# A change to a kernel

A Trainium2 kernel in raw Bass. Each change is traced through the code before it is run; then its result is given, and at the end why.

## The inputs

From the reference program:

~~~python
kernel_name = 'mk_macaron_d1_jaxref_r4_f77b80'
~~~

The reference program's inputs, by name, type and shape:

~~~text
L0_attn_x: float32 [2, 4096, 256]
L0_attn_Wq: float32 [256, 256]
L0_attn_bq: float32 [256]
L0_attn_Wk: float32 [256, 256]
L0_attn_bk: float32 [256]
L0_attn_Wv: float32 [256, 256]
L0_attn_bv: float32 [256]
L0_attn_Wo: float32 [256, 256]
L0_attn_bo: float32 [256]
L0_ffn_mix_kernel: float32 [3, 256]
L0_ffn_W1: float32 [9, 256, 64]
L0_ffn_b1: float32 [9, 64]
L0_ffn_W2: float32 [9, 64, 256]
L0_ffn_b2: float32 [9, 256]
L0_ffn_Wo1: float32 [256, 64]
L0_ffn_bo1: float32 [64]
L0_ffn_Wo2: float32 [64, 9]
L0_ffn_bo2: float32 [9]
L0_ffn_gamma: float32 [256]
L0_ffn_beta: float32 [256]
~~~

## The kernel

This version passes the check below. Parts that the changes do not touch are left out, as marked.

~~~python
import concourse.bass as bass
from concourse import mybir
from contextlib import ExitStack
F32 = mybir.dt.float32
F16 = mybir.dt.float16
BF16 = mybir.dt.bfloat16
ALU = mybir.AluOpType
ACT = mybir.ActivationFunctionType
AX = mybir.AxisListType
P = 128
B, S, D = 2, 4096, 256
NP, DM = 9, 64
DC = D // P
TT = 512
SUB = TT // P
NTT = B * S // TT
NT = S // TT
HC = (DM + NP * DM) // P
EPS = 1e-5
XS = 64.0
WS = 64.0
# ... lines 22 to 29 left out
STATS, ROWS, MIX, ROUTE, HIDDEN = 6, 5, 3, 2, 1
FIRST = ROUTE + 1
GROUPS = ((0, 2), (2, 2), (4, 1))
GROUP_OF = (0, 0, 1, 1, 2)
LAST = HC - 1
XBUF = 3
MASK_LOADS = 3
def macaron(nc, x, Wq, bq, Wk, bk, Wv, bv, Wo, bo, mix, W1, b1, W2, b2, Wo1, bo1, Wo2, bo2,
# ... lines 38 to 45 left out
    with ctx:
        def sb(name, shape, dt=F32):
            return ctx.enter_context(nc.sbuf_tensor(name, shape, dt))
        def sem(name):
            return ctx.enter_context(nc.semaphore(name))
        def cols(a, at, n):
            return a[:, bass.ds(at, n)]
# ... lines 53 to 84 left out
        square = f2.take(SUB * D, BF16)
        hm = f2.take((HC + 1) * TT)
        hhi = f2.take(2 * HC * TT, F16)
        hlo = f2.take(2 * HC * TT, F16)
# ... lines 89 to 111 left out
        w2_hi = sb("w2_hi", [P, HC, D], F16)
        w2_lo = sb("w2_lo", [P, HC, D], F16)
        w2_last = sb("w2_last", [P, D])
# ... lines 115 to 119 left out
        b1c = sb("b1c", [P, HC])
        bo1c = sb("bo1c", [DM, 1])
        kmix = sb("kmix", [P, DC, 3])
        gamma_b = sb("gamma_b", [P, D])
# ... lines 124 to 129 left out
        half = sb("half", [P, SUB])
# ... lines 131 to 137 left out
        w2_mean = sb("w2_mean", [P, HC])
        y_sq = sb("y_sq", [P, SUB])
        y_var = sb("y_var", [P, SUB])
        y_rstd = sb("y_rstd", [P, SUB])
        st = sb("st", [P, SETS, SUB, 6])
        x2_st = sb("x2_st", [P, NTT * SUB * 6])
# ... lines 144 to 150 left out
        PS = ctx.enter_context(nc.psum_tensor("PS", [P, 8, TT], F32))
        H_BANKS = 3
        ps_h, ps_o, ps_n = PS[:, 0:H_BANKS, :], PS[:, 4:6, :], PS[:, 6:8, :]
        ps_route = PS[:, 3, 0:SUB * 16].rearrange("p (u e) -> p u e", u=SUB)[:, :, 0:NP]
        ps_oh = PS[:, 3, TT // 2:].bitcast(F16)
        ps_s, ps_u, ps_x = PS[:, 0:4, :], PS[:, 4:6, :], PS[:, 6:8, :]
        waited = sem("waited")
        weights_in, w2_in, w2_cleared = sem("weights_in"), sem("w2_in"), sem("w2_cleared")
        attention_weights_in = sem("attention_weights_in")
        pool_const, fold_step, folded, woT_psum = sem("pool_const"), sem("fold_step"), sem("folded"), sem("woT_psum")
        fold_sums_done, wqk_hi_done, fold_done = sem("fold_sums_done"), sem("wqk_hi_done"), sem("fold_done")
        woT_done, wqk_psum, wvo_psum = sem("woT_done"), sem("wqk_psum"), sem("wvo_psum")
        x_in = [sem(f"x_in{i}") for i in range(NT)]
        kmix_ready, w1_step, w2_step = sem("kmix_ready"), sem("w1_step"), sem("w2_step")
        w1_ready, w2_ready = sem("w1_ready"), sem("w2_ready")
        n_stat, n_var, n_eps, n_rstd, n_neg, n_shift, n_done = (
            sem("n_" + s) for s in ("stat", "var", "eps", "rstd", "neg", "shift", "done"))
        a_stat, a_var, a_eps, a_rstd, a_neg, a_part, a_shift, a_done = (
            sem("a_" + s) for s in ("stat", "var", "eps", "rstd", "neg", "part", "shift", "done"))
        nT_psum, nT_done, edges_set = sem("nT_psum"), sem("nT_done"), sem("edges_set")
        xa_done, mix_part, mix_done = sem("xa_done"), sem("mix_part"), sem("mix_done")
        xhi_done, xlo_done = sem("xhi_done"), sem("xlo_done")
        h0_psum, h_psum, hb_done, tanh_done = sem("h0_psum"), sem("h_psum"), sem("hb_done"), sem("tanh_done")
        route_psum, route_step, oh_done = sem("route_psum"), sem("route_step"), sem("oh_done")
        ohT_psum, ohT_done, oh_stored, mask_in = sem("ohT_psum"), sem("ohT_done"), sem("oh_stored"), [sem("mask_in0"), sem("mask_in1")]
        hm_done, hhi_done, hlo_done = sem("hm_done"), sem("hhi_done"), sem("hlo_done")
# ... lines 177 to 182 stand in the diff
        maxT_psum, maxrow_psum = sem("maxT_psum"), sem("maxrow_psum")
        sub_done, exp_done, phi_done, plo_done = sem("sub_done"), sem("exp_done"), sem("phi_done"), sem("plo_done")
        u_hi_done, wvo_step = sem("u_hi_done"), sem("wvo_step")
        pv_done, u_done, out_psum, rden_done = sem("pv_done"), sem("u_done"), sem("out_psum"), sem("rden_done")
        a_in = sem("a_in")
        f_in = [sem(f"f_in{i}") for i in range(EARLY)]
        f_stat, f_var, f_eps, f_rstd, f_neg, f_shift, f_scaled = (
            sem("f_" + s) for s in ("stat", "var", "eps", "rstd", "neg", "shift", "scaled"))
        a_rows = [sem(f"a_rows{i}") for i in range(EARLY)]
        xr_in, x2_done, x2_stored = sem("xr_in"), sem("x2_done"), sem("x2_stored")
        x2_sums, x1_sums = sem("x2_sums"), sem("x1_sums")
# ... lines 194 to 232 left out
        def dram_tile(a, i):
            return a[bass.ds(i, 1)].rearrange("a p u d -> p (a u) d")
        def last_step(j):
            return is_int(j, NT - 1)
        def ahead_key_bank(t):
            return 2 if t % 2 == 0 else 0
        AHEAD_KEYS = 3
# ... lines 240 to 245 stand in the diff
            with eng.Fori(3, NT - 3) as j:
                step(j)
            for j in range(NT - 3, NT):
                step(j)
        def over_pairs(eng, j, pair):
            if isinstance(j, int) and j < 2:
                return
# ... lines 253 to 256 left out
            elif not is_int(j, 2):
                with eng.Fori(1, j - 1) as m:
                    pair(m)
        def use(ph, t):
            return ph * NTT + t
        def on(t):
            return 0 <= t < NTT
        def rows_on(ph, t):
            return on(t) and not (ph == 1 and t < AHEAD_ROWS)
        def mix_on(ph, t):
            return on(t) and not (ph == 1 and t == 0)
        def x_rows(t):
            return cols(X, t % NT * SUB * D, SUB * D)
        def n_rows(t):
            return cols(N, t % NT * SUB * D, SUB * D)
        def loads(ph, t):
            return (ph * (NTT // NT) + t // NT + 1) - (1 if ph == 1 and t % NT < EARLY else 0)
# ... lines 274 to 276 left out
            return FIRST_SET + t if early(ph, t) else t % 2
        def counted(ph, t):
            return ph * (NTT - EARLY) + t
        def first_of(ph, t):
            k = t - (NTT - EARLY)
            return [k] if ph == 0 and 0 <= k < EARLY else []
        def out_banks(t):
# ... lines 284 to 289 stand in the diff
        assert FIRST_SET + EARLY == SETS
        FOLD = NTT - ROWS
        h_order = []
        for ph in range(2):
            for t in turns():
                h_order += [(use(ph, t + HIDDEN), c) for c in range(1, HC)] if on(t + HIDDEN) else []
                h_order += [(use(ph, t + FIRST), 0)] if on(t + FIRST) else []
        h_bank = {x: i % H_BANKS for i, x in enumerate(h_order)}
        h_before = {x: h_order[i - H_BANKS] if i >= H_BANKS else None for i, x in enumerate(h_order)}
        def chunk(a, t, c, n=1):
            return cols(a, (t % 2 * HC + c) * TT, n * TT)
        def whole(ph, c):
            return c == LAST
        def groups_before(ph, t):
            return use(ph, t) * (len(GROUPS) - 1)
        def masked_chunk(t, c, n=1):
            return cols(hm, (c + (t % 2 if c == LAST else 0)) * TT, n * TT)
        @block.sync
        def _(sp):
            def load(dst, src, landed, columns=False):
                sp.dma_start(dst, src, allow_slow_non_contiguous=columns).then_inc(landed, 16)
            def load_weights():
# ... lines 312 to 319 left out
                load(b1_s[:, 1:HC], b1_f[DM:].rearrange("(c p) -> p c", p=P), weights_in, columns=True)
# ... lines 321 to 324 left out
                w2_v = w2_s.rearrange("p (c d) -> p c d", c=HC)
                sp.wait_ge(w2_cleared, 1)
# ... lines 327 to 329 left out
                load(gamma_b[:, :], gamma.partition_broadcast(P), w2_in)
                load(beta_b[:, :], beta.partition_broadcast(P), w2_in)
            def load_attention_weights():
                landed = attention_weights_in
                sp.wait_ge(w1_ready, 1)
# ... lines 335 to 341 left out
            def ffn(ph, src, dst):
                def load_rows(t):
                    sp.dma_start(rows4(x_rows(t)), dram_tile(src, t)).then_inc(x_in[t % NT], 16)
                def spread(t):
                    g = use(ph, t)
                    there, m = oh_d[t % 2], chunk(mask, t, 0, HC).rearrange("p (c s) -> p c s", c=HC)
                    sp.wait_ge(ohT_done, g + 1)
                    if g >= 2:
                        sp.wait_ge(mask_in[g % 2], 16 * MASK_LOADS * (g // 2))
                    sp.dma_start(there, oh_t[:, :]).then_inc(oh_stored, 16)
                    if g >= 2:
                        sp.wait_ge(hm_done, HC * (g - 1))
                    sp.wait_ge(edges_set, 2 * ph + 1)
                    sp.wait_ge(oh_stored, 16 * (g + 1))
                    sp.dma_start(m[DM:P, :, :], there[0::2, :].unsqueeze(0).to_broadcast([DM, HC, TT]))\
                        .then_inc(mask_in[g % 2], 16)
                    sp.dma_start(m[0:DM, 1:, :], there[1::2, :].unsqueeze(0).to_broadcast([DM, HC - 1, TT]))\
                        .then_inc(mask_in[g % 2], 16)
                    sp.dma_start(m[0:NP, 0, :], there).then_inc(mask_in[g % 2], 16)
                def store(t):
                    g = use(ph, t)
                    sp.wait_ge(x1_done, g + 1)
# ... lines 364 to 369 stand in the diff
                        load_weights()
                for t in turns():
                    if on(t + ROUTE):
# ... lines 373 to 379 stand in the diff
                        if on(t - 1 + NT):
                            load_rows(t - 1 + NT)
                        elif ph == 0 and t - 1 + NT - NTT < EARLY:
                            load_first(x1_t, 0, [t - 1 + NT - NTT])
            def load_first(src, i, tiles):
                for t in tiles:
                    sp.dma_start(rows4(rows_in[t]), dram_tile(src, i + t)).then_inc(f_in[t], 16)
            def attention(b):
                def load_keys(t):
                    sp.dma_start(rows4(rows_in[t]), dram_tile(x1_t, b * NT + t)).then_inc(a_in, 16)
                def load_residual(j, rows=xr):
                    s = b * NT + j
                    if rows is xr:
                        sp.wait_ge(x2_stored, 16 * (s - 1 if is_int(j, NT - 1) else s) + 1)
                    sp.dma_start(rows4(rows), dram_tile(x1_t, s)).then_inc(xr_in, 16)
                def store(j, rows=xr):
                    s = b * NT + j
                    sp.wait_ge(x2_sums, SUB * s + SUB)
                    sp.dma_start(dram_tile(x2_t, s), rows4(rows)).then_inc(x2_stored, 16)
                sp.wait_ge(stored, 16 * NTT)
                sp.wait_ge(x2_stored, 16 * (b * NT) + 1)
# ... lines 401 to 404 left out
                for t in range(EARLY + 1, NT):
                    sp.wait_ge(aT_lo, DC * (b * NT + t) + DC)
                    sp.wait_ge(a_lo, b * NT + t)
# ... lines 408 to 410 left out
                with sp.Fori(NT - EARLY, NT - 3) as j:
                    store(j)
                    load_residual(j + 1)
                sp.wait_ge(aT_lo, DC * (b * NT + NT) + DC)
                sp.wait_ge(a_lo, b * NT + NT)
                sp.wait_ge(xr_in, 16 * (b * NT + NT - 2))
                load_residual(NT - 2, xr_beside)
                first = (x1_t, (b + 1) * NT) if b + 1 < B else (x2_t, 0)
                sp.wait_ge(pv_done, blocks(sp, b, NT - 1, 0) + SUB)
                load_first(*first, range(EARLY - 1))
                store(NT - 3)
                sp.wait_ge(xr_in, 16 * (b * NT + NT - 1))
                load_residual(NT - 1)
                sp.wait_ge(pv_done, blocks(sp, b, NT - 1, 1) + SUB)
                load_first(*first, range(EARLY - 1, EARLY))
                store(NT - 2, xr_beside)
                if b == B - 1:
                    sp.wait_ge(pv_done, blocks(sp, b, NT - 1, 2) + SUB)
                    for t in range(EARLY, NT):
                        sp.dma_start(rows4(x_rows(t)), dram_tile(x2_t, t)).then_inc(x_in[t % NT], 16)
                store(NT - 1)
            sp.sem_inc(x2_stored, 1)
            ffn(0, x_t, x1_t)
# ... lines 434 to 440 stand in the diff
            g.memset(th[DM:DM + 1, :], 1.0).then_inc(pool_const, 1)
            pool.wait_ge(pool_const, 1)
            g.memset(ident[:, :], 0.0).then_inc(pool_const, 1)
            g.memset(tri[:, :], 0.0).then_inc(pool_const, 1)
            g.memset(half[:, :], -0.5).then_inc(pool_const, 1)
            for e in range(NP):
                g.memset(prio[:, :, e:e + 1], float(NP - e)).then_inc(pool_const, 1)
# ... lines 448 to 452 left out
            def inverse_root(var_ready, eps_done, rstd_done, i, value, scale=1.0):
                wait_apart(pool, var_ready, value)
                g.tensor_scalar(veps[:, i, :], mv[:, i, :, 1], scale ** -2, EPS * scale ** -2, ALU.mult, ALU.add)\
                    .then_inc(eps_done, 1)
                pool.wait_ge(eps_done, value)
                g.tensor_tensor(rstd[:, i, :], veps[:, i, :], half[:, :], ALU.pow).then_inc(rstd_done, 1)
            def norm_scale(value, i, sems, scale=1.0):
                var_ready, eps_done, rstd_done, neg_done, shift_done = sems
                inverse_root(var_ready, eps_done, rstd_done, i, value, scale)
                g.tensor_scalar(neg[:, i, :], mv[:, i, :, 0], -1.0, None, ALU.mult).then_inc(neg_done, 1)
                wait_apart(pool, neg_done, value)
                pool.wait_ge(rstd_done, value)
                g.tensor_tensor(shift[:, i, :], neg[:, i, :], rstd[:, i, :], ALU.mult).then_inc(shift_done, 1)
            def ffn(ph):
                def result_scale(t):
                    k = use(ph, t)
                    pool.wait_ge(sq_done, k + 1)
                    g.tensor_scalar(y_var[:, :], y_sq[:, :], 1.0 / D, EPS, ALU.mult, ALU.add).then_inc(r_eps, 1)
                    pool.wait_ge(r_eps, k + 1)
                    if k >= 1:
                        pool.wait_ge(scaled_done, k)
                    g.tensor_tensor(y_rstd[:, :], y_var[:, :], half[:, :], ALU.pow).then_inc(r_rstd, 1)
                def residual(t):
                    k = use(ph, t)
                    if ph == 0 and t == 0:
                        pool.wait_ge(w2_ready, 1)
                    pool.wait_ge(n_done, k + 1)
                    if t < NTT - 1:
# ... lines 481 to 490 stand in the diff
                        if k >= 2:
                            pool.wait_ge(n_done, k - 1)
                        norm_scale(counted(ph, t + STATS) + 1, rows_set(ph, t + STATS),
                                   (n_var, n_eps, n_rstd, n_neg, n_shift))
                    elif first_of(ph, t):
                        first_scales(0, first_of(ph, t))
                for t in turns():
                    turn(t)
            def attention(b):
                def key_scale(t, i):
# ... lines 501 to 503 left out
                    norm_scale(value, i, (a_var, a_eps, a_rstd, a_neg, a_part), scale=XS)
                    wait_apart(pool, a_part, value)
                    g.tensor_scalar(shift[:, i, :], shift[:, i, :], XS * BETA, None, ALU.add).then_inc(a_shift, 1)
# ... lines 507 to 510 left out
                if b == 0:
                    pool.wait_ge(x1_done, NTT)
# ... lines 513 to 519 left out
            def first_scales(n, tiles):
                for t in tiles:
                    value, i = n * EARLY + t + 1, FIRST_SET + t
                    norm_scale(value, i, (f_var, f_eps, f_rstd, f_neg, f_shift))
                    g.tensor_scalar(key_rstd[:, t, :], rstd[:, i, :], XS, None, ALU.mult)
                    wait_apart(pool, f_shift, value)
                    g.tensor_scalar(key_shift[:, t, :], shift[:, i, :], XS, XS * BETA, ALU.mult, ALU.add)\
# ... lines 527 to 532 left out
        def _(dve):
            v = nc.vector
            v.memset(w2_s[:, 0:D], 0.0).then_inc(w2_cleared, 1)
            def prepare_first():
                w1h, w1l = (w[:, :, :].rearrange("p a b -> p (a b)") for w in (w1_hi, w1_lo))
                dve.wait_ge(weights_in, 16 * W1_LOADS)
                v.tensor_scalar(kmix[:, :, :], kmix[:, :, :], XS, None, ALU.mult).then_inc(kmix_ready, 1)
                v.tensor_scalar(w1h, w1_s, WS, None, ALU.mult).then_inc(w1_step, 1)
                v.tensor_scalar(b1c[:, 1:HC], b1_s[:, 1:HC], XS * WS, None, ALU.mult)
                v.tensor_scalar(b1c[DM:P, 0:1], b1_s[DM:P, 0:1], XS * WS, None, ALU.mult)
# ... lines 543 to 545 left out
                v.scalar_tensor_tensor(out=w1l, in0=w1_s, scalar=WS, in1=w1h, op0=ALU.mult, op1=ALU.subtract)\
                    .then_inc(w1_ready, 1)
                dve.wait_ge(kmix_ready, 1)
            def prepare_second():
                w2h, w2l = (w[:, :, :].rearrange("p a b -> p (a b)") for w in (w2_hi, w2_lo))
                dve.wait_ge(w2_in, 16 * W2_LOADS)
                v.tensor_reduce(w2_mean[:, :], w2_s.rearrange("p (c d) -> p c d", c=HC), AX.X, ALU.add)\
                    .then_inc(w2_step, 1)
                v.tensor_scalar(gamma_b[:, :], gamma_b[:, :], 0.5, None, ALU.mult)
                v.tensor_scalar(beta_b[:, :], beta_b[:, :], 0.5, None, ALU.mult)
                dve.wait_ge(w2_step, 1)
                v.tensor_scalar(w2_mean[:, :], w2_mean[:, :], -1.0 / D, None, ALU.mult).then_inc(w2_step, 1)
# ... lines 558 to 563 left out
                v.tensor_scalar(w2h, w2_s, WS, None, ALU.mult).then_inc(w2_step, 1)
# ... lines 565 to 567 left out
            def fold_offsets():
# ... lines 569 to 575 left out
                v.scalar_tensor_tensor(out=off_s[:, 0:3 * DC], in0=off_s[:, 0:3 * DC], scalar=-1.0 / D,
                                       in1=bqkv_s[:, 0:3 * DC], op0=ALU.mult, op1=ALU.add).then_inc(fold_step, 1)
            def fold_products():
# ... lines 579 to 589 left out
                v.tensor_scalar(wvo_hi[:, :, 0:D], wvo_f, WS, None, ALU.mult).then_inc(wvo_step, 1)
# ... lines 591 to 625 left out
            def mixed_before(ph, t, c):
                dve.wait_ge(xa_done, DC * use(ph, t) + c + 1)
                v.scalar_tensor_tensor(out=cols(xm, c * TT, TT), in0=cols(nT, c * NTC + t % NT * TT, TT),
                                       scalar=kmix[:, c, 0:1], in1=cols(xm, c * TT, TT), op0=ALU.mult, op1=ALU.add)\
                    .then_inc(mix_part, 1)
            def mixed_behind(ph, t, c):
                if t % NT < NT - 1:
                    dve.wait_ge(nT_done, use(ph, t) + 2)
                dve.wait_ge(mix_part, DC * use(ph, t) + c + 1)
                v.scalar_tensor_tensor(out=cols(xm, c * TT, TT), in0=cols(nT, c * NTC + t % NT * TT + 2, TT),
                                       scalar=kmix[:, c, 2:3], in1=cols(xm, c * TT, TT), op0=ALU.mult, op1=ALU.add)\
                    .then_inc(mix_done, 1)
            def mixed_low(ph, t):
                at = use(ph, t) % XBUF * DC * TT
                dve.wait_ge(xhi_done, use(ph, t) + 1)
                v.tensor_tensor(cols(xlo, at, DC * TT), xm, cols(xhi, at, DC * TT), ALU.subtract)\
                    .then_inc(xlo_done, 1)
            nT_edges = nT.rearrange("p (c s) -> p c s", c=DC)
            def set_beginnings():
                v.memset(nT_edges[:, :, 0:1], 0.0)
                v.memset(hb[0:DM, :], XS * WS)
                v.memset(chunk(mask, 0, 0)[0:DM, :], 0.0)
                v.memset(chunk(mask, 1, 0)[0:DM, :], 0.0).then_inc(edges_set, 1)
            def result_scaled(ph, t):
                dve.wait_ge(r_rstd, use(ph, t) + 1)
                for u in range(SUB):
                    at = cols(n_rows(t), u * D, D)
                    ins = v.scalar_tensor_tensor(out=at, in0=at, scalar=y_rstd[:, u:u + 1], in1=gamma_b[:, :],
                                                 op0=ALU.mult, op1=ALU.mult)
                ins.then_inc(scaled_done, 1)
            def result_added(ph, t):
                dve.wait_ge(xb_done, use(ph, t) + 1)
                dve.wait_ge(scaled_done, use(ph, t) + 1)
                v.tensor_tensor(n_rows(t), n_rows(t), x_rows(t), ALU.add).then_inc(x1_done, 1)
            def ffn(ph):
# ... lines 661 to 664 left out
                def input_sum(t, u):
# ... lines 666 to 670 left out
                    ins = v.bn_stats(st[:, rows_set(ph, t), u, :], cols(x_rows(t), u * D, D))
                    if u == SUB - 1:
                        ins.then_inc(n_stat, 1)
                def input_moments(t):
# ... lines 675 to 678 left out
                    dve.wait_ge(x2_sums, SUB * NTT)
                    dve.wait_ge(n_shift, n - 1)
                    for u in range(SUB):
                        ins = v.bn_aggr(mv[:, rows_set(ph, t), u, :], sums_at(t, u))
                    ins.then_inc(n_var, 1)
                def result(t):
                    dve.wait_ge(o_psum, use(ph, t) + 1)
# ... lines 686 to 691 stand in the diff
                        ins = v.bn_stats(sums_at(t, u), cols(n_rows(t), u * D, D))
                    ins.then_inc(x1_sums, 1)
                def route(t, step):
                    k = 4 * use(ph, t)
                    if step == 0:
                        dve.wait_ge(route_psum, use(ph, t) + 1)
                        v.tensor_reduce(r_max[:, :], ps_route, AX.X, ALU.max).then_inc(route_step, 1)
# ... lines 699 to 702 left out
                    if step == 2:
                        dve.wait_ge(route_step, k + 2)
                        v.tensor_tensor(r_pr[:, :, :], r_eq[:, :, :], prio[:, :, :], ALU.mult).then_inc(route_step, 1)
# ... lines 706 to 712 left out
                def masked(t, c):
                    g = use(ph, t)
                    at = masked_chunk(t, c)
                    if c in (0, 2) and t >= 1:
                        dve.wait_ge(hlo_done, groups_before(ph, t - 1) + GROUP_OF[c] + 1)
                    if c == LAST and g >= 2:
                        dve.wait_ge(o_psum, g - 1)
                    if c == 0:
                        dve.wait_ge(mask_in[g % 2], 16 * MASK_LOADS * (g // 2 + 1))
                        dve.wait_ge(hb_done, g + 1)
                        v.tensor_tensor(at, cols(hb, t % 2 * TT, TT), chunk(mask, t, 0), ALU.mult).then_inc(hm_done, 1)
                    else:
                        dve.wait_ge(h_psum, (HC - 1) * g + c)
                        v.scalar_tensor_tensor(out=at, in0=ps_h[:, h_bank[g, c], :], scalar=b1c[:, c:c + 1],
                                               in1=chunk(mask, t, c), op0=ALU.add, op1=ALU.mult).then_inc(hm_done, 1)
                def masked_low(t, i):
                    c, n = GROUPS[i]
                    dve.wait_ge(hhi_done, groups_before(ph, t) + i + 1)
                    v.tensor_tensor(chunk(hlo, t, c, n), masked_chunk(t, c, n), chunk(hhi, t, c, n), ALU.subtract)\
                        .then_inc(hlo_done, 1)
                def turn(t):
                    here, choice, mix, last = on(t + HIDDEN), on(t + ROUTE), mix_on(ph, t + MIX), on(t - 1)
                    rows = on(t + STATS) and not early(ph, t + STATS)
                    if ph == 0 and t == -MIX:
                        prepare_first()
                    if last:
                        result(t - 1)
# ... lines 740 to 776 left out
                    elif first_of(ph, t):
                        first_stats(first_of(ph, t))
                    if last and not left_over(ph, t - 1):
                        result_scaled(ph, t - 1)
                    if here:
                        masked_low(t + HIDDEN, 1)
                        if not whole(ph, LAST):
                            masked_low(t + HIDDEN, 2)
                    if last and not left_over(ph, t - 1):
                        result_added(ph, t - 1)
                        if ph == 0 and 0 <= t - 1 - NT < EARLY:
                            added_sums(t - 1)
                    if ph == 0 and t == -ROUTE:
# ... lines 790 to 797 stand in the diff
                    n = b * (NT - EARLY) + t - EARLY
                    dve.wait_ge(a_in, 16 * n + 16)
                    if not isinstance(t, int) or t > EARLY:
                        dve.wait_ge(a_shift, n)
                    row_sums(rows_in[NT - 1], 0, i, a_stat)
                    row_moments(i, a_stat, a_var, n + 1)
                def key_row(t, u, b=b):
# ... lines 805 to 808 left out
                    ins = v.tensor_scalar(cols(rows, u * D, D), cols(rows, u * D, D), key_rstd[:, t, u:u + 1],
                                          key_shift[:, t, u:u + 1], ALU.mult, ALU.add)
# ... lines 811 to 815 left out
                def keyT_low(t, c, bank, b=b):
                    dve.wait_ge(aT_hi, DC * (b * NT + t) + c + 1)
                    v.tensor_tensor(cols(KT_lo, c * S + t * TT, TT), PS[:, bank + c, :],
# ... lines 819 to 822 left out
                def q_low(j, c, b=b):
                    dve.wait_ge(q_hi_done, DC * (b * NT + j) + c + 1)
                    at = (j & 1) * (DC * TT) + c * TT
                    v.scalar_tensor_tensor(out=cols(q_lo, at, TT), in0=ps_x[:, c, :], scalar=QS / (XS * WS),
                                           in1=cols(q_hi, at, TT), op0=ALU.mult, op1=ALU.subtract)\
                        .then_inc(spare_free[c], 1)
                def score_max(j, m, i, diagonal, before, ring_m):
                    n = before + i
                    lo = i * P if diagonal else 0
                    at = ring_m + i * TT + lo
                    dve.wait_ge(abs_done, n + SUB + 1)
                    if diagonal:
                        v.tensor_tensor(cols(ring, at, P), cols(ring, at, P), tri[:, :], ALU.add)\
                            .then_inc(tri_done, 1)
                        dve.wait_ge(tri_done, SUB * (b * NT + j) + i + 1)
                    if isinstance(m, int) and m == 0 and i == 0:
                        v.tensor_copy(run_max[:, :], cols(ring, at, TT)).then_inc(max_done, 1)
                    else:
                        dve.wait_ge(max_done, n)
                        v.tensor_tensor(run_max[:, lo:], run_max[:, lo:], cols(ring, at, TT - lo), ALU.max)\
                            .then_inc(max_done, 1)
                def shifted(i, diagonal, ring_n):
                    lo = i * P if diagonal else 0
                    at = ring_n + i * TT + lo
                    v.tensor_tensor(cols(ring, at, TT - lo), cols(ring, at, TT - lo), max_row[:, lo:], ALU.subtract)\
# ... lines 848 to 853 left out
                def weighted_low(j):
                    dve.wait_ge(u_hi_done, b * NT + j + 1)
                    v.scalar_tensor_tensor(out=U_lo, in0=ps_u.rearrange("p c s -> p (c s)"), scalar=US, in1=U_hi,
                                           op0=ALU.mult, op1=ALU.subtract).then_inc(u_done, 1)
                def output(s, u, rows=xr):
                    banks = last_banks if is_int(s, NTT - 1) else ps_x
# ... lines 860 to 864 left out
                    v.scalar_tensor_tensor(out=cols(rows, u * D, D), in0=banks[:, u % 2, 0:D],
                                           scalar=rden[:, u:u + 1], in1=cols(rows, u * D, D),
                                           op0=ALU.mult, op1=ALU.add).then_inc(x2_done, 1)
# ... lines 868 to 1019 left out
                if b == B - 1:
                    weighted_low(NT - 1)
                    for u in range(SUB):
                        output(NTT - 1, u)
                        if u >= 1:
                            output_sums(NTT - 1, u - 1, xr)
                    output_sums(NTT - 1, SUB - 1, xr)
# ... lines 1027 to 1031 left out
        def _(act):
# ... lines 1033 to 1035 left out
            def normalised(ph, t):
                g, i = use(ph, t), rows_set(ph, t)
# ... lines 1038 to 1044 left out
                if t >= NT:
                    act.wait_ge(stored, 16 * (g - NT + 1))
                elif ph == 1 and t == EARLY:
                    act.wait_ge(x2_stored, 16 * NTT + 1)
                for u in range(SUB):
                    ins = a.activation(cols(n_rows(t), u * D, D), cols(x_rows(t), u * D, D), ACT.Identity,
                                       bias=shift[:, i, u:u + 1], scale=rstd[:, i, u:u + 1])
                ins.then_inc(n_done, 1)
            def transposed(ph, t):
                act.wait_ge(nT_psum, use(ph, t) + 1)
                a.activation(nT_v[:, :, bass.ds(t % NT * TT + 1, TT)], ps_n, ACT.Copy).then_inc(nT_done, 1)
            def middle(ph, t):
                g = use(ph, t)
                act.wait_ge(nT_done, g + 1)
# ... lines 1059 to 1063 left out
            def x_high(ph, t):
                g = use(ph, t)
                act.wait_ge(mix_done, DC * g + DC)
                if g >= XBUF:
                    act.wait_ge(h_psum, (HC - 1) * (g - XBUF + 1))
                a.activation(cols(xhi, g % XBUF * DC * TT, DC * TT), xm, ACT.Copy).then_inc(xhi_done, 1)
            def squares(ph, t):
                g = use(ph, t)
                act.wait_ge(y_done, g + 1)
                if g >= 1:
                    act.wait_ge(r_eps, g)
# ... lines 1075 to 1080 stand in the diff
                for u in range(SUB):
                    at = cols(rows_in[t], u * D, D)
                    ins = a.activation(at, at, ACT.Identity, bias=key_shift[:, t, u:u + 1], scale=key_rstd[:, t, u:u + 1])
                ins.then_inc(a_rows[t], 1)
            def ffn(ph):
                def scores(t):
                    g = use(ph, t)
# ... lines 1088 to 1091 left out
                    a.activation(th[0:DM, :], h[0:DM, :], ACT.Tanh, bias=bo1c[:, :], scale=1.0 / (XS * WS))\
                        .then_inc(tanh_done, 1)
                    if g >= 2:
                        act.wait_ge(hm_done, HC * (g - 2) + 1)
                    a.activation(cols(hb, t % 2 * TT, TT)[DM:P, :], h[DM:P, :], ACT.Identity, bias=b1c[DM:P, 0:1])\
                        .then_inc(hb_done, 1)
                def one_hot(t):
                    g = use(ph, t)
# ... lines 1100 to 1102 left out
                    a.activation(oh_t[:, :], ps_oh[0:NP, 0:TT], ACT.Copy, scale=1.0 / WS).then_inc(ohT_done, 1)
                def masked_high(t, i):
                    g = use(ph, t)
                    c, n = GROUPS[i]
                    if g >= 2 and i == 0:
                        act.wait_ge(o_psum, g - 1)
                    act.wait_ge(hm_done, HC * g + c + n)
                    a.activation(chunk(hhi, t, c, n), masked_chunk(t, c, n), ACT.Copy).then_inc(hhi_done, 1)
                def fold_sums():
                    act.wait_ge(attention_weights_in, 16 * ATTENTION_LOADS)
                    for i in range(3 * DC):
                        ins = a.activation(cols(wqkv_s, i * D, D), cols(wqkv_s, i * D, D), ACT.Copy,
                                           accum_out=off_s[:, i:i + 1])
# ... lines 1116 to 1122 left out
                def fold_woT():
                    act.wait_ge(woT_psum, 1)
                    a.activation(wo_t, PS[:, 6, :], ACT.Copy).then_inc(woT_done, 1)
                def fold_wqk_high():
                    act.wait_ge(wqk_psum, 1)
                    a.activation(wqk_hi[:, :, :].rearrange("p c d -> p (c d)"), PS[:, 7, :], ACT.Copy, scale=WS)\
# ... lines 1129 to 1137 left out
                def turn(t):
                    here, choice, mix, last = on(t + HIDDEN), on(t + ROUTE), mix_on(ph, t + MIX), on(t - 1)
                    if ph == 0 and t == -MIX:
                        act.wait_ge(kmix_ready, 1)
                    if ph == 0 and t == -ROUTE:
                        act.wait_ge(w1_ready, 1)
                    if choice:
                        scores(t + ROUTE)
                    if mix:
                        middle(ph, t + MIX)
# ... lines 1148 to 1154 stand in the diff
                    if choice:
                        one_hot(t + ROUTE)
                    if mix:
                        x_high(ph, t + MIX)
                    if here:
                        masked_high(t + HIDDEN, 0)
                        masked_high(t + HIDDEN, 1)
                        if not whole(ph, LAST):
# ... lines 1163 to 1167 left out
                for t in turns():
                    turn(t)
            def attention(b):
# ... lines 1171 to 1196 left out
                def keyT_high(t, c, bank, b=b):
                    act.wait_ge(aT_psum, DC * (b * NT + t) + c + 1)
                    a.activation(cols(KT_hi, c * S + t * TT, TT), PS[:, bank + c, :], ACT.Copy)\
# ... lines 1200 to 1206 left out
                def q_high(j, c, b=b):
                    act.wait_ge(q_psum, DC * (b * NT + j) + c + 1)
                    a.activation(cols(q_hi, (j & 1) * (DC * TT) + c * TT, TT), ps_x[:, c, :], ACT.Copy,
                                 scale=QS / (XS * WS)).then_inc(q_hi_done, 1)
                def absolute(i, diagonal, before, ring_m):
                    lo = i * P if diagonal else 0
                    act.wait_ge(s_psum, before + i + 1)
                    a.activation(cols(ring, ring_m + i * TT + lo, TT - lo), ps_s[:, i, lo:], ACT.Abs,
                                 scale=1.0 / (QS * XS * D ** 0.5)).then_inc(abs_done, 1)
# ... lines 1216 to 1314 left out
                if b == 0:
# ... lines 1316 to 1318 left out
                    act.wait_ge(stored, 16 * (NTT - 2))
# ... lines 1320 to 1353 left out
        def _(pe):
            t_ = nc.tensor
            def split_product(dst, pairs, start, stop, skip=False):
                last = 3 * len(pairs) - 1
                n = 0
                for (w_h, w_l), (x_h, x_l) in pairs:
                    for w, xx in ((w_h, x_h), (w_h, x_l), (w_l, x_h)):
                        ins = t_.matmul(dst, w, xx, start=start and n == 0, stop=stop and n == last,
                                        skip_group_check=skip)
                        n += 1
                return ins
# ... lines 1365 to 1368 left out
            def fold_transposes():
                pe.wait_ge(attention_weights_in, 16 * ATTENTION_LOADS)
                pe.wait_ge(nT_done, NTT)
# ... lines 1372 to 1376 left out
            def fold_products():
# ... lines 1378 to 1385 left out
                for d in range(DC):
                    for c in range(DC):
                        ins = t_.matmul(PS[:, 6, d * D:(d + 1) * D], wv_f[:, c * D + d * P:c * D + (d + 1) * P],
# ... lines 1389 to 1392 left out
            def transposed(ph, t):
                g = use(ph, t)
                pe.wait_ge(n_done, g + 1)
                if g >= 1:
                    pe.wait_ge(nT_done, g)
                for c in range(DC):
                    ins = transpose_rows(ps_n[:, c, :], n_rows(t), c)
                ins.then_inc(nT_psum, 1)
            def hidden(ph, t, c):
                g = use(ph, t)
# ... lines 1403 to 1407 left out
                elif before:
                    pe.wait_ge(hm_done, HC * before[0] + before[1] + 1)
                x_at = g % XBUF * DC * TT
                split_product(ps_h[:, h_bank[g, c], :],
# ... lines 1412 to 1414 left out
            def ffn(ph):
                def route(t):
                    pe.wait_ge(tanh_done, use(ph, t) + 1)
                    for u in range(SUB):
                        ins = t_.matmul(ps_route[:, u, :], th[:, u * P:(u + 1) * P], wo2[:, :], start=True, stop=True)
                    ins.then_inc(route_psum, 1)
                def choice(t):
                    pe.wait_ge(oh_done, use(ph, t) + 1)
                    if use(ph, t) >= 1:
                        pe.wait_ge(ohT_done, use(ph, t))
                    for u in range(SUB):
                        ins = t_.transpose(ps_oh[0:NP, u * P:(u + 1) * P], oh[:, u, :], ident16[:, :])
                    ins.then_inc(ohT_psum, 1)
                def path(t, c):
                    g = use(ph, t)
                    if c == 0 and t == NTT - 1:
                        pe.wait_ge(nT_done, g + 1)
                        pe.wait_ge(fold_done, 1)
                    elif c == 0 and g >= 1:
                        pe.wait_ge(y_done, g)
                        if ph == 1 and t == 0:
                            pe.wait_ge(x2_done, SUB * NTT)
                    if whole(ph, c):
                        pe.wait_ge(hm_done, HC * g + c + 1)
                    else:
                        pe.wait_ge(hlo_done, groups_before(ph, t) + GROUP_OF[c] + 1)
                    rows, high, low = masked_chunk(t, c), chunk(hhi, t, c), chunk(hlo, t, c)
                    for u in range(SUB):
                        dst = out_banks(t)[:, u // 2, (u % 2) * D:(u % 2 + 1) * D]
                        if whole(ph, c):
                            ins = t_.matmul(dst, cols(rows, u * P, P), w2_last[:, :], start=False, stop=True,
                                            skip_group_check=True)
                        else:
                            ins = split_product(dst, [((cols(high, u * P, P), cols(low, u * P, P)),
                                                       (w2_hi[:, c, :], w2_lo[:, c, :]))],
# ... lines 1450 to 1456 stand in the diff
                    if choose:
                        route(t + ROUTE)
                    if second:
                        hidden(ph, t + HIDDEN, 1)
                    if here:
                        path(t, 0)
                    if second:
# ... lines 1464 to 1488 left out
                for t in turns():
                    turn(t)
            def attention(b):
                def keys(t, c, bank, b=b):
                    rows_wait(pe, b, t)
                    transpose_rows(PS[:, bank + c, :], rows_in[t if isinstance(t, int) else NT - 1], c)\
# ... lines 1495 to 1497 left out
                def query(j, k, c):
                    pe.wait_ge(spare_free[c], k + 1)
                    split_product(ps_x[:, c, :],
# ... lines 1501 to 1503 left out
                def scores(before, m, i, q, diagonal):
                    lo = i * P if diagonal else 0
                    pe.wait_ge(abs_done, before + i + 1)
                    at = m * TT + i * P
                    split_product(ps_s[:, i, lo:],
                                  [((cols(KT_hi, d * S + at, P), cols(KT_lo, d * S + at, P)),
                                    (cols(q_hi, q + lo + d * TT, TT - lo), cols(q_lo, q + lo + d * TT, TT - lo)))
                                   for d in range(DC)], True, True).then_inc(s_psum, 1)
                def values(before, m, i, diagonal):
                    lo = i * P if diagonal else 0
                    pe.wait_ge(plo_done, before + i + 3)
                    at = (m * SUB + i) * D
                    for c in range(DC):
                        ins = split_product(ps_u[:, c, lo:],
                                            [((cols(KV_hi, at + c * P, P), cols(KV_lo, at + c * P, P)),
                                              (p_hi[:, i * TT + lo:(i + 1) * TT], p_lo[:, i * TT + lo:(i + 1) * TT]))],
                                            is_int(m, 0) and i == 0, i == SUB - 1, skip=True)
# ... lines 1521 to 1649 left out
                if b == 0:
                    pe.wait_ge(y_done, NTT - 1)
# ... lines 1652 to 1654 left out
                    pe.wait_ge(y_done, NTT)
# ... lines 1656 to 1714 left out
~~~

## The check

Each version is built for the chip and then run in the instruction-level simulator with its race detector on. The run must end, and the outputs must be finite and agree with the reference within bounds. A version can fail by a data race, a semaphore race, a deadlock, NaN or inf, wrong values, a read of memory that it has not written, or a refusal by the build. The simulator fills memory that was never written with NaN and refuses most reads of bytes that still belong to an earlier tile.

## Change 1, to the kernel above

~~~diff
--- before.py
+++ after.py
@@ -177,6 +177,9 @@
         o_psum, y_done, sq_done, r_eps, r_rstd = (sem("o_psum"), sem("y_done"), sem("sq_done"), sem("r_eps"),
                                                   sem("r_rstd"))
         scaled_done, xb_done, x1_done, stored = sem("scaled_done"), sem("xb_done"), sem("x1_done"), sem("stored")
+        last_psum, last_y, last_sq, last_eps = sem("last_psum"), sem("last_y"), sem("last_sq"), sem("last_eps")
+        last_rstd, last_scaled, last_added = sem("last_rstd"), sem("last_scaled"), sem("last_added")
+        last_stored = [sem(f"last_stored{u}") for u in range(SUB)]
         a_hi, a_lo, aT_psum, aT_hi, aT_lo = sem("a_hi"), sem("a_lo"), sem("aT_psum"), sem("aT_hi"), sem("aT_lo")
         q_psum, q_hi_done, spare_free = sem("q_psum"), sem("q_hi_done"), [sem("spare_free0"), sem("spare_free1")]
         s_psum, abs_done, tri_done, max_done = sem("s_psum"), sem("abs_done"), sem("tri_done"), sem("max_done")
@@ -240,6 +243,7 @@
         LATE_BANK = 4
         last_banks = PS[:, 4:6, :]
         AHEAD_ROWS = 2
+        ROW_BANKS = (6, 7, 0, 1)
         def over_steps(eng, step):
             for j in range(3):
                 step(j)
@@ -284,6 +288,8 @@
             return ps_n if t == NTT - 1 else ps_o
         def left_over(ph, t):
             return ph == 0 and t >= NTT - 2
+        def by_rows(ph, t):
+            return ph == 1 and t == NTT - 1
         def turns():
             return range(-STATS, NTT + 1)
         FIRST_SET = 2
@@ -364,6 +370,11 @@
                     if g >= 1:
                         sp.wait_ge(stored, 16 * g)
                     sp.dma_start(dram_tile(dst, t), rows4(n_rows(t))).then_inc(stored, 16)
+                def store_by_rows(t):
+                    for u in range(SUB):
+                        sp.wait_ge(last_added, u + 1)
+                        sp.dma_start(dram_tile(dst, t)[:, u, :],
+                                     cols(n_rows(t), u * D, D)).then_inc(last_stored[u], 16)
                 for t in range(NT) if ph == 0 else ():
                     load_rows(t)
                     if t == 2:
@@ -373,7 +384,9 @@
                         spread(t + ROUTE)
                     if ph == 0 and t == 1:
                         load_attention_weights()
-                    if on(t - 1):
+                    if on(t - 1) and by_rows(ph, t - 1):
+                        store_by_rows(t - 1)
+                    elif on(t - 1):
                         store(t - 1)
                         if ph == 1 and t == 1:
                             sp.wait_ge(x2_stored, 16 * NTT + 1)
@@ -434,7 +447,9 @@
             for b in range(B):
                 attention(b)
             ffn(1, x2_t, out_t)
-            sp.wait_ge(stored, 16 * 2 * NTT)
+            sp.wait_ge(stored, 16 * (2 * NTT - 1))
+            for u in range(SUB):
+                sp.wait_ge(last_stored[u], 16)
         @block.gpsimd
         def _(pool):
             g = nc.gpsimd
@@ -481,10 +496,23 @@
                         pool.wait_ge(hm_done, HC * (k + 1) + 1)
                     g.tensor_tensor(rows4(x_rows(t)), rows4(x_rows(t)),
                                     beta_b[:, :].unsqueeze(1).to_broadcast([P, SUB, D]), ALU.add).then_inc(xb_done, 1)
+                def row_scales():
+                    pool.wait_ge(scaled_done, 2 * NTT - 1)
+                    for u in range(SUB):
+                        pool.wait_ge(last_sq, u + 1)
+                        g.tensor_scalar(y_var[:, u:u + 1], y_sq[:, u:u + 1], 1.0 / D, EPS, ALU.mult, ALU.add)\
+                            .then_inc(last_eps, 1)
+                        pool.wait_ge(last_eps, u + 1)
+                        g.tensor_tensor(y_rstd[:, u:u + 1], y_var[:, u:u + 1], half[:, u:u + 1], ALU.pow)\
+                            .then_inc(last_rstd, 1)
                 def turn(t):
-                    if on(t - 1):
+                    if t == NTT - 1:
+                        residual(t)
+                    if on(t - 1) and by_rows(ph, t - 1):
+                        row_scales()
+                    elif on(t - 1):
                         result_scale(t - 1)
-                    if on(t):
+                    if on(t) and t < NTT - 1:
                         residual(t)
                     if on(t + STATS) and not early(ph, t + STATS):
                         k = use(ph, t + STATS)
@@ -686,6 +714,29 @@
                     v.scalar_tensor_tensor(out=n_rows(t), in0=out_banks(t).rearrange("p a b -> p (a b)"),
                                            scalar=1.0 / (XS * WS), in1=n_rows(t), op0=ALU.mult, op1=ALU.add)\
                         .then_inc(y_done, 1)
+                def row_result(t, u):
+                    dve.wait_ge(last_psum, u + 1)
+                    at = cols(n_rows(t), u * D, D)
+                    v.scalar_tensor_tensor(out=at, in0=PS[:, ROW_BANKS[u], 0:D],
+                                           scalar=1.0 / (XS * WS), in1=at, op0=ALU.mult, op1=ALU.add)\
+                        .then_inc(last_y, 1)
+                def row_added(t, u):
+                    at = cols(n_rows(t), u * D, D)
+                    dve.wait_ge(last_rstd, u + 1)
+                    v.scalar_tensor_tensor(out=at, in0=at, scalar=y_rstd[:, u:u + 1], in1=gamma_b[:, :],
+                                           op0=ALU.mult, op1=ALU.mult).then_inc(last_scaled, 1)
+                    dve.wait_ge(last_scaled, u + 1)
+                    v.tensor_tensor(at, at, cols(x_rows(t), u * D, D), ALU.add).then_inc(last_added, 1)
+                def last_turns(t):
+                    result(t - 1)
+                    for u in range(SUB - 1):
+                        row_result(t, u)
+                    result_scaled(ph, t - 1)
+                    result_added(ph, t - 1)
+                    row_result(t, SUB - 1)
+                    dve.wait_ge(xb_done, use(ph, t) + 1)
+                    for u in range(SUB):
+                        row_added(t, u)
                 def added_sums(t):
                     dve.wait_ge(x1_done, t + 1)
                     for u in range(SUB):
@@ -790,8 +841,10 @@
                         prepare_second()
                     if ph == 0 and t == FOLD:
                         fold_offsets()
-                for t in turns():
+                for t in turns() if ph == 0 else turns()[:-2]:
                     turn(t)
+                if ph == 1:
+                    last_turns(NTT - 1)
             def attention(b):
                 s_last = b * NT - 1
                 def key_stats(t, i):
@@ -1075,6 +1128,12 @@
                 for u in range(SUB):
                     ins = a.activation(cols(square, u * D, D), cols(n_rows(t), u * D, D), ACT.Square, accum_out=y_sq[:, u:u + 1])
                 ins.then_inc(sq_done, 1)
+            def row_squares(t):
+                act.wait_ge(r_eps, use(1, t))
+                for u in range(SUB):
+                    act.wait_ge(last_y, u + 1)
+                    a.activation(cols(square, u * D, D), cols(n_rows(t), u * D, D), ACT.Square,
+                                 accum_out=y_sq[:, u:u + 1]).then_inc(last_sq, 1)
             def first_key_rows(t):
                 act.wait_ge(f_scaled, t + 1)
                 act.wait_ge(f_in[t], 16)
@@ -1148,7 +1207,9 @@
                     if ph == 0 and t == NTT - 1:
                         first_key_rows(0)
                         first_key_rows(1)
-                    if last and not (ph == 0 and t == NTT):
+                    if last and by_rows(ph, t - 1):
+                        row_squares(t - 1)
+                    elif last and not (ph == 0 and t == NTT):
                         squares(ph, t - 1)
                     if rows_on(ph, t + ROWS):
                         normalised(ph, t + ROWS)
@@ -1450,7 +1511,23 @@
                                                 c == 0 and u % 2 == 0, c == LAST, skip=True)
                     if c == HC - 1:
                         ins.then_inc(o_psum, 1)
+                def path_by_rows(t):
+                    g = use(ph, t)
+                    pe.wait_ge(nT_done, g + 1)
+                    pe.wait_ge(hlo_done, groups_before(ph, t) + len(GROUPS) - 1)
+                    pe.wait_ge(hm_done, HC * g + HC)
+                    for u in range(SUB):
+                        dst = PS[:, ROW_BANKS[u], 0:D]
+                        for c in range(LAST):
+                            split_product(dst, [((cols(chunk(hhi, t, c), u * P, P), cols(chunk(hlo, t, c), u * P, P)),
+                                                 (w2_hi[:, c, :], w2_lo[:, c, :]))],
+                                          c == 0, False, skip=True)
+                        t_.matmul(dst, cols(masked_chunk(t, LAST), u * P, P), w2_last[:, :], start=False, stop=True,
+                                  skip_group_check=True).then_inc(last_psum, 1)
                 def turn(t):
+                    if by_rows(ph, t):
+                        path_by_rows(t)
+                        return
                     here, second, choose = on(t), on(t + HIDDEN), on(t + ROUTE)
                     if ph == 0 and t == 0:
                         pe.wait_ge(w2_ready, 1)
~~~

### Trace

**Step 1. The hunks in order.**
- 177: eleven new semaphores: seven `last_*` and four `last_stored`.
- 240/284: `ROW_BANKS = (6, 7, 0, 1)`, and `by_rows`, true only for ph 1, t = 15.
- 364/373/434: SP stores tile 15 row by row; the final wait becomes `stored` 16·31 plus each `last_stored`.
- 481: Pool gets `row_scales` (columns of `y_var` and `y_rstd`). `residual(15)` moves before `result_scale(14)`, in both phases.
- 686/790: DVE gets `row_result`, `row_added` and `last_turns`; phase 1 loses turns 15 and 16.
- 1075/1148: ACT gets `row_squares`.
- 1450: PE gets `path_by_rows`, writing banks 6, 7, 0, 1.

**Step 2. PE inputs.** NTT = 16, HC = 5, LAST = 4, g = 31. `pe.wait_ge(hlo_done, groups_before(ph, t) + len(GROUPS) - 1)` is 62 + 2 = 64. `masked_low` runs for groups 0 and 1 only, because `whole` is true for LAST, so the total is 32·2 = 64. Those groups cover chunks 0..3, exactly `range(LAST)`. Each `masked_low` waits for `hhi_done`, so the high halves are covered too. `hm_done` 31·5 + 5 = 160 is the total. Chunk LAST sits at index 4 + 1 = 5 of the six in `hm`. DVE makes the `hm_done` and `hlo_done` increments for tile 15 in turn 14, which `turns()[:-2]` (-6..14) keeps.

**Step 3. Are the four banks free?** Banks 6 and 7 were last used by the tile 15 transposes, whose reader is ACT; `pe.wait_ge(nT_done, g + 1)` = 32 closes this. Banks 0 and 1 held hidden results. Chunks 1..4 are read by DVE `masked`, covered by `hm_done` 160. Chunk 0 is read by ACT in `scores`: the tanh read is covered by `tanh_done`, which PE waited for in `route(15)`, and the hb read by `hb_done` 32, which DVE waits for before its chunk 0 `hm_done`. All readers are finished. Meanwhile DVE may read banks 4 and 5 in `result(14)`, which are disjoint.

**Step 4. Accumulation flags and collisions.** For each u, c = 0 starts with `start` true on its first product only, in a bank of its own, and the fp32 `w2_last` product ends it. By the Trainium skill's PSUM page, a starting matmul clears the written bits of its whole bank on the quadrants written; four separate banks leave no other open group to harm. `last_psum` rides on the last matmul of row u. DVE reads bank 6 while PE fills 7, then 0, then 1. No bank is shared between reader and writer.

**Step 5. Is there a cycle through the DVE order?** The order is `result(14)`, `row_result` 0..2, `result_scaled(14)`, `result_added(14)`, `row_result` 3, `row_added` 0..3.
- `result(14)` needs `o_psum` 31, which PE gives in turn 14.
- `row_result` needs only PE, whose waits were met by DVE turn 14 and ACT.
- `result_scaled(14)` needs `r_rstd` 31: Pool turn 15, from `sq_done` 31, from ACT `squares(14)`, from `y_done` 31, already given.
- Pool's `row_scales` needs `scaled_done` 2·16 − 1 = 31. Phase 0 gives 16 in total, the left-over ones having been counted by the old waits as well; phase 1 tiles 0..14 give 15. Result: 31, issued before any `row_added`.
- ACT `row_squares` waits for `r_eps` 31, from Pool turn 15, then `last_y` 1..4. `row_result` 3 waits for nothing of ACT's `row_squares`.

The chain is acyclic.

**Step 6. Hazards on the small tiles.** ACT overwrites `y_sq` column 0 after `r_eps` 31, so Pool's read for tile 14 is done. Pool overwrites `y_var` after `scaled_done` 31, which follows `r_rstd` 31, hence after the previous pow read it. `y_rstd` column 0 is rewritten after DVE's tile 14 use, by the same wait. For u = 1..3 each engine touches a different column from its neighbour's. Pool reads `y_var` u after `last_eps` u + 1, so the unordered Q7 cores are covered. `square` was last written by `squares(14)`, whose `sq_done` precedes `r_eps` 31.

**Step 7. `n_rows(15)`, slot 7.** ACT wrote it in `normalised`; DVE sees it through `last_psum`, since PE waited for `n_done` before transposing. Could a DVE read after its own write be stale? The vector page of the Trainium skill warns that queue order alone does not protect this. Row u goes `last_y` → `last_sq` → `last_eps` → `last_rstd` before `row_added` reads it, and the second operation waits for `last_scaled` u + 1. ACT's read of the row is also before DVE's overwrite by that chain. Both dependencies have semaphores.

**Step 8. The moved residual.** `residual(15)` takes neither the `t < NTT - 1` branch nor anything from `result_scale(14)`; it needs `n_done` 16 or 32, given at ACT turn 10. The readers of the raw rows, statistics and normalisation, precede that. `xb_done` still rises in tile order. In phase 0, `on(t) and t < NTT - 1` prevents a second call at t = 15. DVE waits for `xb_done` 32 before reading `x_rows(15)`. The move is harmless.

**Step 9. Removed increments.** `o_psum`, `y_done`, `sq_done`, `r_eps`, `r_rstd`, `scaled_done`, `x1_done` and `stored` each end one lower. Printed waits: `masked` uses g − 1 = 30; `path(14)` uses `y_done` 30; `normalised` uses `stored` up to 16·24; `store(14)` uses `x1_done` 31 and `stored` 16·30; the end uses 16·31. None asks for the 32nd. DVE's left-out lines 740 to 776 in turns 15 and 16 cannot be seen; every printed flag except `last` is false there.

**Step 10. Stores and legality.** `dram_tile(dst, t)[:, u, :]` is [P, D], matching the [P, 256] source. Each DMA has its own semaphore, waited for at 16, so no two in flight share a count. `last_added` u + 1 follows the final write of row u. `row_result` has one PSUM input and one SBUF input, legal on DVE. Pool touches only SBUF. Eleven more semaphores on the declarations shown stay under the 256 on the core, of which some are reserved.

**Step 11. Weighing.** No printed line yields a fault. The riskiest new access is PE's write to banks 0 and 1, recently hidden-layer banks; `pe.wait_ge(hm_done, HC * g + HC)` closes it. The remaining doubt lies in the omitted DVE turn lines. The forecast is that the version passes.

Verdict before the run: it passes the check (chance of passing: 91 in 100).

### Result

The version passed the check. It also gave the right result on a Trainium2 chip.

## Why change 1 passed

A near version failed with a data race:

~~~text
PsumBankConflict: PSUM bank conflict (core 0): DVE READ(PS) and the earlier PE WRITE(PS) both use PSUM bank 6, partitions 0-31, and nothing orders them: the earlier instruction is PE instruction #7410 and engine DVE is only synchronized with PE instructions through #7397.
Prior Instruction I-21482 :  PE Matmult out=[dt.float32@PS_set+3328:[[4096, 128], [1, 256]]] in=[dt.float32@w2_last_set:[[256, 128], [1, 256]], dt.float32@R2_set+10880:[[16384, 128], [1, 128]]] start_tensor_calc=False stop_tensor_calc=True tile_size=(128, 128) tile_position=(0, 0)  update:S[last_psum]++1
[cut]
~~~

From that version to this one:

~~~diff
--- before.py
+++ after.py
@@ -244,4 +244,5 @@
         last_banks = PS[:, 4:6, :]
         AHEAD_ROWS = 2
+        ROW_BANKS = (6, 7, 0, 1)
         def over_steps(eng, step):
             for j in range(3):
@@ -717,5 +718,5 @@
                     dve.wait_ge(last_psum, u + 1)
                     at = cols(n_rows(t), u * D, D)
-                    v.scalar_tensor_tensor(out=at, in0=out_banks(t)[:, u // 2, (u % 2) * D:(u % 2 + 1) * D],
+                    v.scalar_tensor_tensor(out=at, in0=PS[:, ROW_BANKS[u], 0:D],
                                            scalar=1.0 / (XS * WS), in1=at, op0=ALU.mult, op1=ALU.add)\
                         .then_inc(last_y, 1)
@@ -1517,9 +1518,9 @@
                     pe.wait_ge(hm_done, HC * g + HC)
                     for u in range(SUB):
-                        dst = out_banks(t)[:, u // 2, (u % 2) * D:(u % 2 + 1) * D]
+                        dst = PS[:, ROW_BANKS[u], 0:D]
                         for c in range(LAST):
                             split_product(dst, [((cols(chunk(hhi, t, c), u * P, P), cols(chunk(hlo, t, c), u * P, P)),
                                                  (w2_hi[:, c, :], w2_lo[:, c, :]))],
-                                          c == 0 and u % 2 == 0, False, skip=True)
+                                          c == 0, False, skip=True)
                         t_.matmul(dst, cols(masked_chunk(t, LAST), u * P, P), w2_last[:, :], start=False, stop=True,
                                   skip_group_check=True).then_inc(last_psum, 1)
~~~

The easiest place to break is PE filling one row's sums while DVE reads the row before.

`last_psum` rises once per row, after 4·3 + 1 = 13 matmuls, and `dve.wait_ge(last_psum, u + 1)` orders DVE behind that row only. Nothing holds PE back from row u + 1 until DVE has read row u.

In the near version `out_banks(t)[:, u // 2, ...]` put rows 0 and 1 in bank 6. The reported write at `PS_set+3328` is 6·512 + 256, row 1's half of bank 6. It is PE #7410, while DVE is synchronized through #7397, exactly 13 earlier. The DVE read is therefore very likely row 0's. Disjoint columns do not help: the PSUM skill page and the message both treat two engines in one bank and quadrant as a conflict.

`ROW_BANKS = (6, 7, 0, 1)` gives each row its own bank on both the write and the read side. Each row's first product now starts its own accumulation with `c == 0`. Reuse of banks 6 and 7 is covered by `pe.wait_ge(nT_done, g + 1)`. For banks 0 and 1, `pe.wait_ge(hm_done, HC * g + HC)` covers DVE's hidden-result reads, and ACT's chunk 0 reads through `hb_done`.

The trace in hindsight. The forecast was right. Step 4 decided it, reading bank 6 while 7, then 0, then 1 are filled; step 3 supplied the prior readers of all four banks.

Recounted: `hlo_done` 64, `hm_done` 160, `scaled_done` 31, `stored` up to 16·24 in `normalised`.

Step 9 rested partly on left-out DVE turn lines, and step 2's group 0 and `masked` calls also lie there. The pass settles those doubts for this run.

To carry over. When one PSUM result is split so that another engine reads early pieces while TensorE writes later ones, check that pieces in flight together lie in different banks, or in different quadrants, not merely in different columns. Then check who last read each newly borrowed bank, and that each piece starts its own accumulation.
